# A change to a kernel

A Trainium2 kernel in Tile. Each change is traced through the code before it is run; then its result is given, and at the end why.

## The inputs

From the reference program:

~~~python
kernel_name = 'mk_xattn_ffn_d1_seqx_r4_11aa29'
~~~

The reference program's inputs, by name, type and shape:

~~~text
x: float32 [8, 512, 256]
ctx_2048: float32 [8, 512, 512]
mask_BxS2_fk1: float32 [8, 512]
L0_xattn_W_src: float32 [512, 512]
L0_xattn_b_src: float32 [512]
L0_xattn_W_tgt: float32 [256, 256]
L0_xattn_b_tgt: float32 [256]
L0_xattn_W_out: float32 [256, 512]
L0_xattn_b_out: float32 [256]
L0_ffn_gate_w: float32 [16, 256]
L0_ffn_w_gate: float32 [16, 256, 128]
L0_ffn_w_up: float32 [16, 256, 128]
L0_ffn_w_down: float32 [16, 128, 256]
L0_ffn_sw_gate: float32 [256, 128]
L0_ffn_sw_up: float32 [256, 128]
L0_ffn_sw_down: float32 [128, 256]
~~~

## The kernel

This version passes the check below. Lines that stand in the diff are not repeated here, as marked.

~~~python
import math
from contextlib import ExitStack
import concourse.bass as bass
import concourse.tile as tile
from concourse import mybir
from concourse.masks import make_identity
from concourse._compat import with_exitstack
F32 = mybir.dt.float32
F32R = mybir.dt.float32r
F16 = mybir.dt.float16
BF16 = mybir.dt.bfloat16
I32 = mybir.dt.int32
AF = mybir.ActivationFunctionType
ALU = mybir.AluOpType
AX = mybir.AxisListType
PSUM = bass.MemoryType.PSUM
DRAM = bass.MemoryType.DRAM
@with_exitstack
def kernel_body(
    ctx: ExitStack,
    tc: tile.TileContext,
    x: bass.AP,
    cx: bass.AP,
    mask: bass.AP,
    W_src: bass.AP,
    b_src: bass.AP,
    W_tgt: bass.AP,
    b_tgt: bass.AP,
    W_out: bass.AP,
    b_out: bass.AP,
    gate_w: bass.AP,
    w_gate: bass.AP,
    w_up: bass.AP,
    w_down: bass.AP,
    sw_gate: bass.AP,
    sw_up: bass.AP,
    sw_down: bass.AP,
    out: bass.AP,
):
    nc = tc.nc
    P = 128
    B, S, D = x.shape
    CS = cx.shape[2]
    NH = 8
    HD = D // NH
    NT = S // P
    KC = CS // P
    E, _, H = w_gate.shape
    NE = E + 1
    TOPK = 8
    SCALE = 1.0 / math.sqrt(HD)
# ... lines 52 to 61 stand in the diff
    ident = const.tile([P, P], F32, name="ident")
    make_identity(nc, ident)
    lsh = const.tile([P, 1], F32, name="lsh")
    nc.vector.memset(lsh, LSH)
    def rsqrt(dst, src, n, parts=P):
        half = small.tile([P, 8], F32, tag="rs_h", name="rs_h")[:parts, :n]
        tmp = small.tile([P, 8], F32, tag="rs_t", name="rs_t")[:parts, :n]
        itm = small.tile([P, 8], I32, tag="rs_i", name="rs_i")[:parts, :n]
        nc.vector.tensor_scalar(half, src, -0.5, None, ALU.mult)
        nc.vector.tensor_scalar(itm, src.bitcast(I32), 1, None, ALU.logical_shift_right)
        nc.vector.tensor_scalar(dst.bitcast(I32), itm, -1, 0x5F3759DF, ALU.mult, ALU.add)
        for _ in range(3):
            nc.vector.tensor_tensor(tmp, dst, dst, ALU.mult)
            nc.vector.tensor_tensor(tmp, tmp, half, ALU.mult)
            nc.vector.scalar_tensor_tensor(dst, tmp, 1.5, dst, ALU.add, ALU.mult)
    def ln_stats(xb):
        st = small.tile([P, NT, 6], F32, tag="ln_st", name="ln_st")
        mv = small.tile([P, NT, 2], F32, tag="ln_mv", name="ln_mv")
        ve = small.tile([P, NT], F32, tag="ln_ve", name="ln_ve")
        rs = small.tile([P, NT], F32, tag="ln_rs", name="ln_rs")
        for c in range(NT):
            nc.vector.bn_stats(st[:, c, :], xb[:, c, :])
            nc.vector.bn_aggr(mv[:, c, :], st[:, c, :])
        nc.vector.tensor_scalar(ve, mv[:, :, 1], EPS, None, ALU.add)
        rsqrt(rs, ve, NT)
        return mv, rs
    def split(hi, lo, src, hi_eng="act", lo_eng="dve"):
        if hi_eng == "act":
            nc.scalar.copy(hi, src)
        elif hi_eng == "dve":
            nc.vector.tensor_copy(hi, src)
        else:
            nc.gpsimd.tensor_scalar(hi, src, 1.0, None, ALU.mult)
        eng = nc.vector if lo_eng == "dve" else nc.gpsimd
        eng.tensor_tensor(lo, src, hi.bitcast(F32), ALU.subtract)
    def mm3(ps, lh, ll, rh, rl, start, stop):
        nc.tensor.matmul(ps, ll, rh, start=start, stop=False)
        nc.tensor.matmul(ps, lh, rl, start=False, stop=False)
        nc.tensor.matmul(ps, lh, rh, start=False, stop=stop)
    gwh = const.tile([P, 2, E], F32R, name="gwh")
# ... lines 102 to 116 stand in the diff
        return ap.tile([P, NT, D], F32, tag="n4", name=name, bufs=2)
    xt = {}
    cxt = {}
    def load_x(b):
        xt[b] = ap.tile([P, NT, D], F32, tag="x", name=f"x{b}", bufs=3)
# ... lines 122 to 131 stand in the diff
    wth = wpool.tile([P, 2, D], F32R, name="wth")
    wtl = wpool.tile([P, 2, D], F32R, name="wtl")
    woh = wpool.tile([P, 4, D], F32R, name="woh")
    wol = wpool.tile([P, 4, D], F32R, name="wol")
    bkc = wpool.tile([P, 2], F32, name="bkc")
# ... lines 137 to 171 stand in the diff
    def transposed(name, ins, n):
        ps = misc(name)
# ... lines 174 to 227 stand in the diff
        xn = n4(f"xn{b}")
        for c in range(NT):
            nc.vector.tensor_scalar(xn[:, c, :], xb[:, c, :], mv[:, c, 0:1], rs[:, c : c + 1], ALU.subtract, ALU.mult)
        xh = ap.tile([P, 2, S], F32R, tag="xh", name=f"xh{b}")
        xl = ap.tile([P, 2, S], F32R, tag="xl", name=f"xl{b}")
# ... lines 233 to 252 stand in the diff
        nc.sync.dma_start(mb, mask[b : b + 1, :].to_broadcast([P, S]))
        ps = misc(f"q{b}{m}")
        for k in range(2):
            mm3(ps, wth[:, k, m * P : (m + 1) * P], wtl[:, k, m * P : (m + 1) * P], s["xh"][:, k, :], s["xl"][:, k, :], k == 0, k == 1)
        nc.vector.scalar_tensor_tensor(mb, ps, bqc[:, m : m + 1], mb, ALU.add, ALU.mult)
# ... lines 258 to 269 stand in the diff
        for k in range(KC):
            mm3(ps, wsh[:, k, m * P : (m + 1) * P], wsl[:, k, m * P : (m + 1) * P], s["ch"][:, k, :], s["cl"][:, k, :], k == 0, k == KC - 1)
        kh = stage(f"kh{b}{m}")
# ... lines 273 to 285 stand in the diff
        for i in range(2):
            c = 2 * g + i
            for k in range(KC):
                mm3(ps[:, i * D : (i + 1) * D], s["ch"][:, k, c * P : (c + 1) * P], s["cl"][:, k, c * P : (c + 1) * P], wsh[:, k, D : 2 * D], wsl[:, k, D : 2 * D], k == 0, k == KC - 1)
        v3 = v3s[b % 2]
        pv = ps.rearrange("p (i h d) -> p i h d", i=2, h=NH)
        cs = slice(2 * g, 2 * g + 2)
        b1 = v3[:, cs, :, 0:HD]
        b2 = v3[:, cs, :, HD + 1 : 2 * HD + 1]
        b3 = v3[:, cs, :, 2 * HD + 1 : 3 * HD + 1]
        r1 = row(f"vr{b}{g}").rearrange("p (i h d) -> p i h d", i=2, h=NH)
        nc.scalar.copy(b1, pv)
# ... lines 298 to 306 stand in the diff
                for k in range(2):
# ... lines 308 to 362 stand in the diff
        nc.vector.reciprocal(r, oc[:, :, HD : HD + 1])
        t = ap.tile([P, NT, HD], F32, tag="ot", name=f"ot{b}{h}", bufs=2)
# ... lines 365 to 550 stand in the diff
    import numpy as _np
    import concourse.bacc as _bacc
    import concourse.tile as _tile
    from concourse import mybir as _mybir
    from concourse.bass_utils import run_bass_kernel_spmd as _run
    nc = _bacc.Bacc("TRN2", target_bir_lowering=False, num_devices=1)
    arrays, args = {}, []
    for name in _INS:
        a = _np.ascontiguousarray(inputs[name])
        if a.dtype.kind in "iu":
            a = a.astype(_np.int64)
        arrays[f"in_{name}_dram"] = a
        args.append(nc.dram_tensor(f"in_{name}_dram", a.shape, _mybir.dt.from_np(a.dtype), kind="ExternalInput").ap())
    for i, (shape, dtype) in enumerate(_OUTS):
        dt = _mybir.dt.from_np(_np.dtype(dtype))
        args.append(nc.dram_tensor(f"out_{i}_dram", shape, dt, kind="ExternalOutput").ap())
    with _tile.TileContext(nc) as tc:
        kernel_body(tc, *args)
    r = _run(nc, [arrays], core_ids=[0])
    got = tuple(r.results[0][f"out_{i}_dram"] for i in range(len(_OUTS)))
    return got[0]
~~~

## The check

Each version is built for the chip and then run in the instruction-level simulator with its race detector on. The run must end, and the outputs must be finite and agree with the reference within bounds. A version can fail by a data race, a semaphore race, a deadlock, NaN or inf, wrong values, a read of memory that it has not written, or a refusal by the build. The simulator fills memory that was never written with NaN and refuses most reads of bytes that still belong to an earlier tile. Tile gives a tile its slot at its first write; tiles of one tag take their slots in the order in which the code first writes them, while other ready work may be reordered; a deadlock over slots is found when the kernel is built.

## Change 1, to the kernel above

~~~diff
--- before.py
+++ after.py
@@ -52,10 +52,10 @@
     LSH = 10.0 * math.log(2.0)
     NEG = -1.0e30
     EPS = 1e-5
-    NSLOT = 8
     VW = 97
     WN = 1536
-    FB = 1
+    LEAD = 3
+    FB = 2
     const = ctx.enter_context(tc.tile_pool(name="const", bufs=1))
     dram = ctx.enter_context(tc.tile_pool(name="dram", bufs=2, space=DRAM))
     small = ctx.enter_context(tc.tile_pool(name="small", bufs=2))
@@ -102,15 +102,13 @@
     gwl = const.tile([P, 2, E], F32R, name="gwl")
     wpool = ctx.enter_context(tc.tile_pool(name="wpool", bufs=1))
     ap = ctx.enter_context(tc.tile_pool(name="ap", bufs=1))
-    psS = ctx.enter_context(tc.tile_pool(name="psS", bufs=2, space=PSUM))
-    pso = ctx.enter_context(tc.tile_pool(name="pso", bufs=1, space=PSUM))
-    psm = ctx.enter_context(tc.tile_pool(name="psm", bufs=1, space=PSUM))
+    psm = ctx.enter_context(tc.tile_pool(name="psm", bufs=4, space=PSUM))
     psy = ctx.enter_context(tc.tile_pool(name="psy", bufs=1, space=PSUM))
     psg = ctx.enter_context(tc.tile_pool(name="psgu", bufs=1, space=PSUM))
     def misc(name):
         return psm.tile([P, 512], F32, tag="misc", name=name)
     def row(name, dt=F32, parts=P):
-        return ap.tile([P, S], dt, tag="row", name=name, bufs=4)[:parts, :]
+        return ap.tile([P, S], dt, tag="row", name=name, bufs=2)[:parts, :]
     def stage(name):
         return ap.tile([P, S], F32R, tag="stage", name=name, bufs=4)
     def n4(name):
@@ -122,10 +120,13 @@
         nc.sync.dma_start(xt[b], x[b].rearrange("(c p) d -> p c d", p=P))
     def load_ctx(b):
         t = []
-        for g in range(2):
-            th = ap.tile([P, 2, CS], F32, tag="cx", name=f"cx{b}{g}", bufs=2)
-            nc.sync.dma_start(th, cx[b, g * 256 : (g + 1) * 256, :].rearrange("(c p) f -> p c f", p=P))
-            t += [th[:, 0, :], th[:, 1, :]]
+        for c in range(NT):
+            if b == 0 and c >= 2:
+                th = ap.tile([P, CS], F32, tag="p32", name=f"cx{b}{c}", bufs=3)
+            else:
+                th = ap.tile([P, CS], F32, tag="cx", name=f"cx{b}{c}", bufs=2)
+            nc.sync.dma_start(th, cx[b, c * P : (c + 1) * P, :])
+            t.append(th)
         cxt[b] = t
     wsh = wpool.tile([P, KC, 2 * D], F32R, name="wsh")
     wsl = wpool.tile([P, KC, 2 * D], F32R, name="wsl")
@@ -137,35 +138,31 @@
     bvc = wpool.tile([P, 2], F32, name="bvc")
     bqc = wpool.tile([P, 2], F32, name="bqc")
     bob = wpool.tile([P, D], F32, name="bob")
-    mrow = dram.tile([B, S], F32, name="mrow", bufs=1)
+    kscr = dram.tile([2 * B, 67, 4, S], F32, name="kscr", bufs=1)
+    qscr = dram.tile([2 * B, 65, 4, S], F32, name="qscr", bufs=1)
     wdr = dram.tile([NE, P, WN], F32, name="wdr", bufs=1)
-    load_x(0)
-    load_ctx(0)
     wt_n = ap.tile([P, 2, D], F32, tag="x", name="wt_n", bufs=3)
     nc.sync.dma_start(wt_n, W_tgt.rearrange("(c p) f -> p c f", p=P))
+    load_x(0)
     ws_n = []
     for g in range(2):
         t = n4(f"ws_n{g}").rearrange("p c d -> p (c d)").rearrange("p (c f) -> p c f", c=2)
         nc.sync.dma_start(t, W_src[g * 256 : (g + 1) * 256, :].rearrange("(c p) f -> p c f", p=P))
         ws_n += [t[:, 0, :], t[:, 1, :]]
-    wo_n = ap.tile([P, 2, 2 * D], F32, tag="x", name="wo_n", bufs=3)
-    nc.sync.dma_start(wo_n, W_out.rearrange("(c p) f -> p c f", p=P))
+    load_ctx(0)
+    m8 = row("m8", parts=B)
+    nc.sync.dma_start(m8, mask)
     with nc.allow_non_contiguous_dma("bias columns"):
+        nc.sync.dma_start(bqc, b_tgt.rearrange("(c p) -> p c", p=P))
         nc.sync.dma_start(bkc, b_src[0:D].rearrange("(c p) -> p c", p=P))
         nc.sync.dma_start(bvc, b_src[D : 2 * D].rearrange("(c p) -> p c", p=P))
-        nc.sync.dma_start(bqc, b_tgt.rearrange("(c p) -> p c", p=P))
-    nc.sync.dma_start(bob, b_out.unsqueeze(0).to_broadcast([P, D]))
-    m8 = row("m8", parts=B)
-    nc.sync.dma_start(m8, mask)
     nc.vector.tensor_scalar(m8, m8, 0.0, NEG, ALU.is_equal, ALU.mult)
-    nc.sync.dma_start(mrow, m8)
-    gw_n = row("gw_n", parts=E)[:, :D]
-    nc.sync.dma_start(gw_n, gate_w)
-    kst = [ap.tile([99, S], F32R, name=f"kst{i}") for i in range(NSLOT)]
-    qst = [ap.tile([99, S], F32R, name=f"qst{i}") for i in range(NSLOT)]
-    for i in range(NSLOT):
-        nc.gpsimd.memset(kst[i][96:99, :].bitcast(F32), 1.0)
-        nc.gpsimd.memset(qst[i][96:99, :].bitcast(F32), 1.0)
+    o16 = row("o16", parts=16)
+    nc.gpsimd.memset(o16, 1.0)
+    for g in range(2):
+        nc.sync.dma_start(kscr[:, 64].rearrange("(b g) j s -> b g j s", g=2)[:, g], m8.unsqueeze(1).to_broadcast([B, 4, S]))
+    nc.sync.dma_start(kscr[:, 65:67].rearrange("n r j s -> n (r j) s"), o16.unsqueeze(1).to_broadcast([16, 8, S]))
+    nc.sync.dma_start(qscr[:, 64], o16.unsqueeze(1).to_broadcast([16, 4, S]))
     v3s = [ap.tile([P, NT, NH, VW], BF16, name=f"v3_{i}") for i in range(2)]
     for i in range(2):
         nc.gpsimd.memset(v3s[i][:, :, :, HD : HD + 1], 1.0)
@@ -174,54 +171,67 @@
         for i, a in enumerate(ins):
             nc.tensor.transpose(ps[:, i * P : (i + 1) * P], a, ident)
         return ps[:, :n]
-    for ic in range(2):
-        ps = transposed(f"wtT{ic}", [wt_n[:, oc, ic * P : (ic + 1) * P] for oc in range(2)], D)
-        split(wth[:, ic, :], wtl[:, ic, :], ps)
-    for ic in range(KC):
-        ps = transposed(f"wsT{ic}", [ws_n[oc][:, ic * P : (ic + 1) * P] for oc in range(4)], 2 * D)
-        split(wsh[:, ic, :], wsl[:, ic, :], ps)
-    for ic in range(4):
-        ps = transposed(f"woT{ic}", [wo_n[:, oc, ic * P : (ic + 1) * P] for oc in range(2)], D)
-        split(woh[:, ic, :], wol[:, ic, :], ps)
-    onesf = row("onesf")[:, :P]
-    nc.vector.memset(onesf, 1.0)
-    bvf = row("bvf")[:, :D]
-    bvh = stage("bvh")[:, :D]
-    bvl = stage("bvl")[:, :D]
-    for c in range(2):
-        nc.vector.tensor_scalar(bvf[:, c * P : (c + 1) * P], onesf, bvc[:, c : c + 1], None, ALU.mult)
-    split(bvh, bvl, bvf)
-    psb = misc("psb")
-    for c in range(2):
-        mm3(psb[:, :D], bvh[:, c * P : (c + 1) * P], bvl[:, c * P : (c + 1) * P], woh[:, 2 + c, :], wol[:, 2 + c, :], c == 0, c == 1)
-    nc.vector.tensor_tensor(bob, psb[:, :D], bob, ALU.add)
-    gsq = row("gsq", parts=E)[:, :D]
-    gss = small.tile([E, 1], F32, name="gss")
-    grs = small.tile([E, 1], F32, name="grs")
-    nc.vector.tensor_tensor(gsq, gw_n, gw_n, ALU.mult)
-    nc.vector.tensor_reduce(gss, gsq, AX.X, ALU.add)
-    nc.vector.tensor_scalar(gss, gss, 1e-24, None, ALU.max)
-    rsqrt(grs, gss, 1, E)
-    nc.vector.tensor_scalar(gw_n, gw_n, grs, None, ALU.mult)
-    psgw = misc("psgw")
-    for c in range(2):
-        nc.tensor.transpose(psgw[:, c * E : (c + 1) * E], gw_n[:, c * P : (c + 1) * P], ident[:E, :E])
-    split(gwh.rearrange("p c e -> p (c e)"), gwl.rearrange("p c e -> p (c e)"), psgw[:, : 2 * E])
+    def setup_qk():
+        for ic in range(2):
+            ps = transposed(f"wtT{ic}", [wt_n[:, oc, ic * P : (ic + 1) * P] for oc in range(2)], D)
+            split(wth[:, ic, :], wtl[:, ic, :], ps)
+        for ic in range(KC):
+            ps = transposed(f"wsT{ic}", [ws_n[oc][:, ic * P : (ic + 1) * P] for oc in range(4)], 2 * D)
+            split(wsh[:, ic, :], wsl[:, ic, :], ps)
+    def setup_out():
+        wo_n = ap.tile([P, 2, 2 * D], F32, tag="x", name="wo_n", bufs=3)
+        nc.sync.dma_start(wo_n, W_out.rearrange("(c p) f -> p c f", p=P))
+        nc.sync.dma_start(bob, b_out.unsqueeze(0).to_broadcast([P, D]))
+        for ic in range(4):
+            ps = transposed(f"woT{ic}", [wo_n[:, oc, ic * P : (ic + 1) * P] for oc in range(2)], D)
+            split(woh[:, ic, :], wol[:, ic, :], ps)
+        onesf = ap.tile([P, S], F32, tag="p32", name="onesf", bufs=3)[:, :P]
+        nc.vector.memset(onesf, 1.0)
+        bvf = ap.tile([P, S], F32, tag="p32", name="bvf", bufs=3)[:, :D]
+        bvh = stage("bvh")[:, :D]
+        bvl = stage("bvl")[:, :D]
+        for c in range(2):
+            nc.vector.tensor_scalar(bvf[:, c * P : (c + 1) * P], onesf, bvc[:, c : c + 1], None, ALU.mult)
+        split(bvh, bvl, bvf)
+        psb = misc("psb")
+        for c in range(2):
+            mm3(psb[:, :D], bvh[:, c * P : (c + 1) * P], bvl[:, c * P : (c + 1) * P], woh[:, 2 + c, :], wol[:, 2 + c, :], c == 0, c == 1)
+        nc.vector.tensor_tensor(bob, psb[:, :D], bob, ALU.add)
+    def setup_gate():
+        gw_n = row("gw_n", parts=E)[:, :D]
+        nc.sync.dma_start(gw_n, gate_w)
+        gsq = row("gsq", parts=E)[:, :D]
+        gss = small.tile([E, 1], F32, name="gss")
+        grs = small.tile([E, 1], F32, name="grs")
+        nc.vector.tensor_tensor(gsq, gw_n, gw_n, ALU.mult)
+        nc.vector.tensor_reduce(gss, gsq, AX.X, ALU.add)
+        nc.vector.tensor_scalar(gss, gss, 1e-24, None, ALU.max)
+        rsqrt(grs, gss, 1, E)
+        nc.vector.tensor_scalar(gw_n, gw_n, grs, None, ALU.mult)
+        psgw = misc("psgw")
+        for c in range(2):
+            nc.tensor.transpose(psgw[:, c * E : (c + 1) * E], gw_n[:, c * P : (c + 1) * P], ident[:E, :E])
+        split(gwh.rearrange("p c e -> p (c e)"), gwl.rearrange("p c e -> p (c e)"), psgw[:, : 2 * E])
     def prep_w(e):
         sg, su, sd = (w_gate[e], w_up[e], w_down[e]) if e < E else (sw_gate, sw_up, sw_down)
-        raw = row(f"raw{e}")
-        r4 = raw.rearrange("p (k j h) -> p k j h", k=2, j=2)
-        rawd = row(f"rawd{e}")[:, :D]
+        raw = ap.tile([P, 768], F32, tag="raw", name=f"raw{e}", bufs=1)
+        r4 = raw[:, 0:512].rearrange("p (k j h) -> p k j h", k=2, j=2)
         nc.sync.dma_start(r4[:, :, 0, :], sg.rearrange("(k p) h -> p k h", p=P))
         nc.sync.dma_start(r4[:, :, 1, :], su.rearrange("(k p) h -> p k h", p=P))
-        nc.sync.dma_start(rawd, sd)
+        nc.sync.dma_start(raw[:, 512:768], sd)
         w = wtile(f"wp{e}")
-        split(w[:, 0:512], w[:, 512:1024], raw)
-        split(w[:, 1024:1280], w[:, 1280:1536], rawd)
-        nc.sync.dma_start(wdr[e], w.bitcast(F32))
+        split(w[0][:, 0:512], w[0][:, 512:1024], raw[:, 0:512])
+        split(w[1][:, 0:256], w[1][:, 256:512], raw[:, 512:768])
+        nc.sync.dma_start(wdr[e, :, 0:1024], w[0].bitcast(F32))
+        nc.sync.dma_start(wdr[e, :, 1024:1536], w[1].bitcast(F32))
+        return w
     def wtile(name):
-        return ap.tile([P, WN], F32R, tag="w", name=name, bufs=3)
+        wu = ap.tile([P, 1024], F32R, tag="wu", name=name + "u", bufs=3)
+        wd = ap.tile([P, 512], F32R, tag="wd", name=name + "d", bufs=3)
+        return wu, wd
     st = {}
+    def start(b):
+        st[b] = {}
     def prep_x(b):
         xb = xt[b]
         mv, rs = ln_stats(xb)
@@ -233,20 +243,20 @@
         for k in range(2):
             ps = transposed(f"xT{b}{k}", [xn[:, c, k * P : (k + 1) * P] for c in range(NT)], S)
             split(xh[:, k, :], xl[:, k, :], ps)
-        for c in range(NT):
-            nc.gpsimd.tensor_tensor(xb[:, c, :], xb[:, c, :], bob, ALU.add)
-        st[b] = {"xh": xh, "xl": xl}
-    def prep_ctx(b):
+        st[b]["xh"], st[b]["xl"] = xh, xl
+    def prep_ctx(b, c):
         t = cxt[b]
-        ch = ap.tile([P, KC, S], F32R, tag="ch", name=f"ch{b}")
-        cl = ap.tile([P, KC, S], F32R, tag="cl", name=f"cl{b}")
-        for c in range(NT):
+        if c == 0:
+            st[b]["ch"] = ap.tile([P, KC, S], F32R, tag="ch", name=f"ch{b}")
+            st[b]["cl"] = ap.tile([P, KC, S], F32R, tag="cl", name=f"cl{b}")
+        ch, cl = st[b]["ch"], st[b]["cl"]
+        if True:
             ps = transposed(f"cT{b}{c}", [t[c][:, k * P : (k + 1) * P] for k in range(KC)], S)
             p3 = ps.rearrange("p (k s) -> p k s", k=KC)
             split(ch[:, :, c * P : (c + 1) * P], cl[:, :, c * P : (c + 1) * P], p3)
-        st[b]["ch"], st[b]["cl"] = ch, cl
-    def slot(b, h):
-        return (b * NH + h) % NSLOT
+    def stack(b, h):
+        q, k = st[b][f"pair{h // 2}"]
+        return q[:, h % 2, :], k[:, h % 2, :]
     def proj_q(b, m):
         s = st[b]
         mb = row(f"mb{b}{m}")
@@ -258,12 +268,9 @@
         qh = stage(f"qh{b}{m}")
         ql = stage(f"ql{b}{m}")
         split(qh, ql, mb, "act", "pool")
-        for j in range(4):
-            sl = slot(b, 4 * m + j)
-            r = slice(j * HD, (j + 1) * HD)
-            nc.sync.dma_start(qst[sl][0:32, :].bitcast(F32), qh[r, :].bitcast(F32))
-            nc.sync.dma_start(qst[sl][32:64, :].bitcast(F32), qh[r, :].bitcast(F32))
-            nc.sync.dma_start(qst[sl][64:96, :].bitcast(F32), ql[r, :].bitcast(F32))
+        n = 2 * b + m
+        nc.sync.dma_start(qscr[n, 0:32].rearrange("r j s -> j r s"), qh.bitcast(F32))
+        nc.sync.dma_start(qscr[n, 32:64].rearrange("r j s -> j r s"), ql.bitcast(F32))
     def proj_k(b, m):
         s = st[b]
         ps = misc(f"k{b}{m}")
@@ -273,13 +280,19 @@
         kl = stage(f"kl{b}{m}")
         nc.scalar.activation(kh, ps, AF.Identity, bias=bkc[:, m : m + 1])
         nc.vector.scalar_tensor_tensor(kl, ps, bkc[:, m : m + 1], kh.bitcast(F32), ALU.add, ALU.subtract)
-        for j in range(4):
-            sl = slot(b, 4 * m + j)
-            r = slice(j * HD, (j + 1) * HD)
-            nc.sync.dma_start(kst[sl][0:32, :].bitcast(F32), kh[r, :].bitcast(F32))
-            nc.sync.dma_start(kst[sl][32:64, :].bitcast(F32), kl[r, :].bitcast(F32))
-            nc.sync.dma_start(kst[sl][64:96, :].bitcast(F32), kh[r, :].bitcast(F32))
-            nc.sync.dma_start(kst[sl][96:97, :].bitcast(F32), mrow[b : b + 1, :])
+        n = 2 * b + m
+        nc.sync.dma_start(kscr[n, 32:64].rearrange("r j s -> j r s"), kh.bitcast(F32))
+        nc.sync.dma_start(kscr[n, 0:32].rearrange("r j s -> j r s"), kl.bitcast(F32))
+    def load_pair(b, p):
+        n = 2 * b + p // 2
+        j = slice(2 * (p % 2), 2 * (p % 2) + 2)
+        q = ap.tile([99, 2, S], F32R, tag="qst", name=f"qst{b}{p}", bufs=3)
+        nc.sync.dma_start(q[0:32].bitcast(F32), qscr[n, 0:32, j])
+        nc.sync.dma_start(q[32:97].bitcast(F32), qscr[n, :, j])
+        k = ap.tile([99, 2, S], F32R, tag="kst", name=f"kst{b}{p}", bufs=3)
+        nc.sync.dma_start(k[0:32].bitcast(F32), kscr[n, 32:64, j])
+        nc.sync.dma_start(k[32:99].bitcast(F32), kscr[n, :, j])
+        st[b][f"pair{p}"] = (q, k)
     def proj_v(b, g):
         s = st[b]
         ps = misc(f"v{b}{g}")
@@ -298,9 +311,9 @@
         nc.vector.tensor_tensor(r1, pv, b1, ALU.subtract)
         nc.vector.tensor_copy(b2, r1)
         nc.gpsimd.tensor_tensor(b3, r1, b2, ALU.subtract)
-    def out_proj(b, nm, lh, ll, wk):
+    def out_proj(b, g, nm, lh, ll, wk):
         xb = xt[b]
-        for g in range(2):
+        if True:
             ps = misc(f"{nm}{b}{g}")
             for i in range(2):
                 c = 2 * g + i
@@ -308,55 +321,58 @@
                     mm3(ps[:, i * D : (i + 1) * D], lh[k][:, c * P : (c + 1) * P], ll[k][:, c * P : (c + 1) * P], woh[:, wk + k, :], wol[:, wk + k, :], k == 0, k == 1)
             xg = xb[:, 2 * g : 2 * g + 2, :].rearrange("p c d -> p (c d)")
             nc.vector.tensor_tensor(xg, ps, xg, ALU.add)
-    def xpart(b):
+    def xpart(b, g):
         s = st[b]
-        out_proj(b, "xo", [s["xh"][:, k, :] for k in range(2)], [s["xl"][:, k, :] for k in range(2)], 0)
-    def scores_max(b, h):
-        sl = slot(b, h)
-        if h % 4 == 0:
-            st[b][f"nm{h // 4}"] = small.tile([P, NT, 4], F32, tag="nm", name=f"nm{b}{h}")
-        nm = st[b][f"nm{h // 4}"]
+        for c in range(2 * g, 2 * g + 2):
+            nc.gpsimd.tensor_tensor(xt[b][:, c, :], xt[b][:, c, :], bob, ALU.add)
+        out_proj(b, g, "xo", [s["xh"][:, k, :] for k in range(2)], [s["xl"][:, k, :] for k in range(2)], 0)
+    def scores_max(b, h, c):
+        qs, ks = stack(b, h)
+        if h % 2 == 0 and c == 0:
+            st[b]["nm", h // 2] = small.tile([P, NT, 2], F32, tag="nm", name=f"nm{b}{h}")
+        nm = st[b]["nm", h // 2]
+        ps = misc(f"s1_{b}{h}{c}")
+        nc.tensor.matmul(ps, qs[0:97, c * P : (c + 1) * P], ks[0:97, :], start=True, stop=True)
+        nc.vector.tensor_reduce(nm[:, c, h % 2 : h % 2 + 1], ps, AX.X, ALU.max, negate=True)
+    def max_rows(b, p):
+        nm = st[b]["nm", p]
+        mx = small.tile([P, NT, 2, 2], F32R, tag="mx", name=f"mx{b}{p}")
+        nc.vector.tensor_copy(mx[:, :, 0, :], nm)
+        nc.vector.tensor_tensor(mx[:, :, 1, :], nm, mx[:, :, 0, :].bitcast(F32), ALU.subtract)
+        ps = misc(f"mT{b}{p}")
         for c in range(NT):
-            ps = psS.tile([P, S], F32, tag="s", name=f"s1_{b}{h}{c}")
-            nc.tensor.matmul(ps, qst[sl][0:97, c * P : (c + 1) * P], kst[sl][0:97, :], start=True, stop=True)
-            nc.vector.tensor_reduce(nm[:, c, h % 4 : h % 4 + 1], ps, AX.X, ALU.max, negate=True)
-    def max_rows(b, g):
-        nm = st[b][f"nm{g}"]
-        mx = small.tile([P, NT, 4, 2], F32R, tag="mx", name=f"mx{b}{g}")
-        nc.vector.tensor_copy(mx[:, :, :, 0], nm)
-        nc.vector.tensor_tensor(mx[:, :, :, 1], nm, mx[:, :, :, 0].bitcast(F32), ALU.subtract)
-        ps = misc(f"mT{b}{g}")
+            nc.tensor.transpose(ps[:4, c * P : (c + 1) * P], mx[:, c].rearrange("p j h -> p (j h)").bitcast(F32), ident)
+        mt = row(f"mt{b}{p}", F32, 4)
+        nc.scalar.copy(mt.bitcast(F32R), ps[:4, :])
+        ms = dram.tile([2, 2, S], F32, tag="ms", name=f"ms{b}{p}")
+        nc.sync.dma_start(ms.rearrange("j h s -> (j h) s"), mt)
+        nc.sync.dma_start(st[b][f"pair{p}"][0][97:99].bitcast(F32), ms)
+    def probs(b, h, c):
+        qs, ks = stack(b, h)
+        ps = misc(f"s2_{b}{h}{c}")
+        nc.tensor.matmul(ps, ks[0:99, c * P : (c + 1) * P], qs[0:99, :], start=True, stop=True)
+        p32 = ap.tile([P, S], F32, tag="p32", name=f"p32_{b}{h}{c}", bufs=3)
+        ph = ap.tile([P, S], F16, tag="ph", name=f"ph_{b}{h}{c}", bufs=6)
+        pl = ap.tile([P, S], F16, tag="pl", name=f"pl_{b}{h}{c}", bufs=6)
+        nc.scalar.activation(p32, ps, AF.Exp, bias=lsh, scale=SCALE)
+        nc.scalar.activation(ph, ps, AF.Exp, bias=lsh, scale=SCALE)
+        nc.gpsimd.tensor_tensor(pl, p32, ph, ALU.subtract)
+        st[b][h, c] = (ph, pl)
+    def attend(b, h, k):
+        s = st[b]
+        if k == 0:
+            s["po"] = psm.tile([P, NT, P], F32, tag="misc", name=f"o{b}{h}")
+        po = s["po"]
+        v3 = v3s[b % 2]
+        ph, pl = s.pop((h, k))
         for c in range(NT):
-            nc.tensor.transpose(ps[:8, c * P : (c + 1) * P], mx[:, c].rearrange("p h j -> p (h j)").bitcast(F32), ident)
-        mt = row(f"mt{b}{g}", F32, 8)
-        nc.scalar.copy(mt.bitcast(F32R), ps[:8, :])
-        for j in range(4):
-            nc.sync.dma_start(qst[slot(b, 4 * g + j)][97:99, :].bitcast(F32), mt[2 * j : 2 * j + 2, :])
-    def probs(b, h):
-        sl = slot(b, h)
-        P4 = []
-        for c in range(NT):
-            ps = psS.tile([P, S], F32, tag="s", name=f"s2_{b}{h}{c}")
-            nc.tensor.matmul(ps, kst[sl][0:99, c * P : (c + 1) * P], qst[sl][0:99, :], start=True, stop=True)
-            p32 = row(f"p32_{b}{h}{c}")
-            ph = ap.tile([P, S], F16, tag="ph", name=f"ph_{b}{h}{c}", bufs=6)
-            pl = ap.tile([P, S], F16, tag="pl", name=f"pl_{b}{h}{c}", bufs=6)
-            nc.scalar.activation(p32, ps, AF.Exp, bias=lsh, scale=SCALE)
-            nc.scalar.activation(ph, ps, AF.Exp, bias=lsh, scale=SCALE)
-            nc.gpsimd.tensor_tensor(pl, p32, ph, ALU.subtract)
-            P4.append((ph, pl))
-        return P4
-    def attend(b, h, P4):
-        s = st[b]
-        v3 = v3s[b % 2]
+            nc.tensor.matmul(po[:, c, 0:VW], ph[:, c * P : (c + 1) * P], v3[:, k, h, :], start=(k == 0 and c == 0), stop=False, skip_group_check=True)
+            nc.tensor.matmul(po[:, c, 0 : 2 * HD + 1], pl[:, c * P : (c + 1) * P], v3[:, k, h, 0 : 2 * HD + 1], start=False, stop=(k == NT - 1), skip_group_check=True)
+        if k < NT - 1:
+            return
         if h == 0:
             s["on"] = n4(f"on{b}")
         on = s["on"]
-        po = pso.tile([P, NT, P], F32, tag="o", name=f"o{b}{h}")
-        for k, (ph, pl) in enumerate(P4):
-            for c in range(NT):
-                nc.tensor.matmul(po[:, c, 0:VW], ph[:, c * P : (c + 1) * P], v3[:, k, h, :], start=(k == 0 and c == 0), stop=False, skip_group_check=True)
-                nc.tensor.matmul(po[:, c, 0 : 2 * HD + 1], pl[:, c * P : (c + 1) * P], v3[:, k, h, 0 : 2 * HD + 1], start=False, stop=(k == NT - 1), skip_group_check=True)
         oc = ap.tile([P, NT, VW], F32, tag="oc", name=f"oc{b}{h}", bufs=2)
         nc.scalar.copy(oc, po[:, :, 0:VW])
         r = small.tile([P, NT, 1], F32, tag="orc", name=f"orc{b}{h}")
@@ -365,186 +381,235 @@
         nc.vector.tensor_tensor(t, oc[:, :, HD + 1 : 2 * HD + 1], oc[:, :, 2 * HD + 1 : VW], ALU.add)
         nc.vector.tensor_tensor(t, t, oc[:, :, 0:HD], ALU.add)
         nc.vector.tensor_tensor(on[:, :, h * HD : (h + 1) * HD], t, r.to_broadcast([P, NT, HD]), ALU.mult)
-    def finish(b):
+    def finish_t(b, k):
         on = st[b]["on"]
-        oh, ol = [], []
-        for k in range(2):
-            ps = transposed(f"oT{b}{k}", [on[:, c, k * P : (k + 1) * P] for c in range(NT)], S)
-            oh.append(stage(f"oh{b}{k}"))
-            ol.append(stage(f"ol{b}{k}"))
-            split(oh[k], ol[k], ps)
-        out_proj(b, "oo", oh, ol, 2)
+        ps = transposed(f"oT{b}{k}", [on[:, c, k * P : (k + 1) * P] for c in range(NT)], S)
+        oh, ol = stage(f"oh{b}{k}"), stage(f"ol{b}{k}")
+        split(oh, ol, ps)
+        st[b]["oT", k] = (oh, ol)
+    def finish_o(b, g):
+        o = [st[b]["oT", k] for k in range(2)]
+        out_proj(b, g, "oo", [o[0][0], o[1][0]], [o[0][1], o[1][1]], 2)
     fs = {}
     def ffn_prep(b):
-        xb = xt[b]
-        mv, rs = ln_stats(xb)
-        xf = n4(f"xf{b}")
-        for c in range(NT):
-            nc.vector.tensor_scalar(xf[:, c, :], xb[:, c, :], mv[:, c, 0:1], rs[:, c : c + 1], ALU.subtract, ALU.mult)
-        fh = ap.tile([P, 2, S], F32R, tag="fh", name=f"fh{b}", bufs=FB)
-        fl = ap.tile([P, 2, S], F32R, tag="fl", name=f"fl{b}", bufs=FB)
-        for k in range(2):
-            ps = transposed(f"fT{b}{k}", [xf[:, c, k * P : (k + 1) * P] for c in range(NT)], S)
-            split(fh[:, k, :], fl[:, k, :], ps)
-        ss = small.tile([P, NT], F32, tag="ss", name=f"ss{b}")
-        rn = small.tile([P, NT], F32, tag="rn", name=f"rn{b}")
-        nc.vector.tensor_tensor(ss, rs, rs, ALU.mult)
-        nc.vector.scalar_tensor_tensor(ss, ss, float(D), mv[:, :, 1], ALU.mult, ALU.mult)
-        nc.vector.tensor_scalar(ss, ss, 1e-24, None, ALU.max)
-        rsqrt(rn, ss, NT)
-        lg = misc(f"lg{b}")[:, : NT * E].rearrange("p (c e) -> p c e", c=NT)
-        for c in range(NT):
+        d = {}
+        def norm():
+            xb = xt[b]
+            d["mv"], d["rs"] = ln_stats(xb)
+            d["xf"] = n4(f"xf{b}")
+            for c in range(NT):
+                nc.vector.tensor_scalar(d["xf"][:, c, :], xb[:, c, :], d["mv"][:, c, 0:1], d["rs"][:, c : c + 1], ALU.subtract, ALU.mult)
+        def trans(k):
+            if k == 0:
+                d["fh"] = ap.tile([P, 2, S], F32R, tag="fh", name=f"fh{b}", bufs=FB)
+                d["fl"] = ap.tile([P, 2, S], F32R, tag="fl", name=f"fl{b}", bufs=FB)
+            ps = transposed(f"fT{b}{k}", [d["xf"][:, c, k * P : (k + 1) * P] for c in range(NT)], S)
+            split(d["fh"][:, k, :], d["fl"][:, k, :], ps)
+        def xnorm():
+            ss = small.tile([P, NT], F32, tag="ss", name=f"ss{b}")
+            d["rn"] = small.tile([P, NT], F32, tag="rn", name=f"rn{b}")
+            nc.vector.tensor_tensor(ss, d["rs"], d["rs"], ALU.mult)
+            nc.vector.scalar_tensor_tensor(ss, ss, float(D), d["mv"][:, :, 1], ALU.mult, ALU.mult)
+            nc.vector.tensor_scalar(ss, ss, 1e-24, None, ALU.max)
+            rsqrt(d["rn"], ss, NT)
+        def logits():
+            lt = misc(f"lt{b}")
             for k in range(2):
-                mm3(lg[:, c, :], fh[:, k, c * P : (c + 1) * P], fl[:, k, c * P : (c + 1) * P], gwh[:, k, :], gwl[:, k, :], k == 0, k == 1)
-        sc = small.tile([P, NT, E], F32, tag="sc", name=f"sc{b}")
-        nc.vector.tensor_tensor(sc, lg, rn.unsqueeze(2).to_broadcast([P, NT, E]), ALU.mult)
-        nc.scalar.activation(sc, sc, AF.Tanh, scale=0.5)
-        nc.vector.tensor_scalar(sc, sc, 0.5, 0.5, ALU.mult, ALU.add)
-        t8 = small.tile([P, NT, TOPK], F32, tag="t8", name=f"t8{b}")
-        rep = small.tile([P, NT, E], F32, tag="rep", name=f"rep{b}")
-        for c in range(NT):
-            nc.vector.max(t8[:, c, :], sc[:, c, :])
-            nc.vector.match_replace(rep[:, c, :], t8[:, c, :], sc[:, c, :], 0.0)
-        sm = small.tile([P, NT], F32, tag="sm", name=f"sm{b}")
-        nc.vector.tensor_reduce(sm, t8, AX.X, ALU.add)
-        nc.vector.tensor_scalar(sm, sm, 2.0, None, ALU.mult)
-        nc.vector.reciprocal(sm, sm)
-        nc.vector.tensor_tensor(sc, sc, rep, ALU.subtract)
-        nc.vector.tensor_tensor(sc, sc, sm.unsqueeze(2).to_broadcast([P, NT, E]), ALU.mult)
-        pc = misc(f"gT{b}")
-        for c in range(NT):
-            nc.tensor.transpose(pc[:E, c * P : (c + 1) * P], sc[:, c, :], ident)
-        ct = row(f"ct{b}", parts=E)
-        nc.scalar.copy(ct, pc[:E, :])
-        cd = dram.tile([E, S], F32, tag="cd", name=f"cd{b}")
-        nc.sync.dma_start(cd, ct)
-        fs[b] = [fh, fl, cd, None, None]
-    def up(b, e):
-        fh, fl, cd = fs[b][:3]
-        w = wtile(f"w{b}_{e}")
-        nc.sync.dma_start(w.bitcast(F32), wdr[e])
+                mm3(lt[:E, :], gwh[:, k, :], gwl[:, k, :], d["fh"][:, k, :], d["fl"][:, k, :], k == 0, k == 1)
+            ls = row(f"ls{b}", parts=E)
+            nc.scalar.copy(ls, lt[:E, :])
+            d["ls"] = ls
+        def route():
+            lg = misc(f"lg{b}")[:, : NT * E].rearrange("p (c e) -> p c e", c=NT)
+            for c in range(NT):
+                nc.tensor.transpose(lg[:, c, :], d["ls"][:, c * P : (c + 1) * P], ident[:E, :E])
+            sc = small.tile([P, NT, E], F32, tag="sc", name=f"sc{b}")
+            d["sc"] = sc
+            nc.vector.tensor_tensor(sc, lg, d["rn"].unsqueeze(2).to_broadcast([P, NT, E]), ALU.mult)
+            nc.scalar.activation(sc, sc, AF.Tanh, scale=0.5)
+            nc.vector.tensor_scalar(sc, sc, 0.5, 0.5, ALU.mult, ALU.add)
+            t8 = small.tile([P, NT, TOPK], F32, tag="t8", name=f"t8{b}")
+            rep = small.tile([P, NT, E], F32, tag="rep", name=f"rep{b}")
+            for c in range(NT):
+                nc.vector.max(t8[:, c, :], sc[:, c, :])
+                nc.vector.match_replace(rep[:, c, :], t8[:, c, :], sc[:, c, :], 0.0)
+            sm = small.tile([P, NT], F32, tag="sm", name=f"sm{b}")
+            nc.vector.tensor_reduce(sm, t8, AX.X, ALU.add)
+            nc.vector.tensor_scalar(sm, sm, 2.0, None, ALU.mult)
+            nc.vector.reciprocal(sm, sm)
+            nc.vector.tensor_tensor(sc, sc, rep, ALU.subtract)
+            nc.vector.tensor_tensor(sc, sc, sm.unsqueeze(2).to_broadcast([P, NT, E]), ALU.mult)
+        def spread():
+            pc = misc(f"gT{b}")
+            for c in range(NT):
+                nc.tensor.transpose(pc[:E, c * P : (c + 1) * P], d["sc"][:, c, :], ident)
+            ct = row(f"ct{b}", parts=E)
+            nc.scalar.copy(ct, pc[:E, :])
+            cd = dram.tile([E, S], F32, tag="cd", name=f"cd{b}")
+            nc.sync.dma_start(cd, ct)
+            fs[b] = [d["fh"], d["fl"], cd, None, None, {}]
+        return [norm, lambda: trans(0), lambda: trans(1), logits, xnorm, route, spread]
+    order = [E] + list(range(E))
+    def up_g(b, e):
+        f = fs[b]
+        fh, fl, cd = f[:3]
+        if b == 0:
+            w = prep_w(e)
+        else:
+            w = wtile(f"w{b}_{e}")
+            nc.scalar.dma_start(w[0].bitcast(F32), wdr[e, :, 0:1024])
+            nc.scalar.dma_start(w[1].bitcast(F32), wdr[e, :, 1024:1536])
+        cb = None
         if e < E:
             cb = ap.tile([P, S], F32, tag="cb", name=f"cb{b}_{e}", bufs=3)
             nc.sync.dma_start(cb, cd[e : e + 1, :].to_broadcast([P, S]))
         g = psg.tile([P, S], F32, tag="g", name=f"g{b}_{e}")
-        u = psg.tile([P, S], F32, tag="u", name=f"u{b}_{e}")
-        for j, ps in ((0, g), (1, u)):
-            for k in range(2):
-                o = (2 * k + j) * H
-                mm3(ps, w[:, o : o + H], w[:, 512 + o : 512 + o + H], fh[:, k, :], fl[:, k, :], k == 0, k == 1)
-        a = ap.tile([P, S], F32, tag="act", name=f"act{b}_{e}", bufs=3)
+        for k in range(2):
+            o = 2 * k * H
+            mm3(g, w[0][:, o : o + H], w[0][:, 512 + o : 512 + o + H], fh[:, k, :], fl[:, k, :], k == 0, k == 1)
+        a = ap.tile([P, S], F32, tag="act", name=f"act{b}_{e}", bufs=2)
         nc.scalar.activation(a, g, AF.Tanh, scale=0.5)
         nc.vector.scalar_tensor_tensor(a, a, 1.0, g, ALU.add, ALU.mult)
         if e < E:
             nc.gpsimd.tensor_tensor(a, a, cb, ALU.mult)
+        f[4] = (w, a)
+    def up_u(b, e):
+        f = fs[b]
+        fh, fl = f[:2]
+        w, a = f[4]
+        u = psg.tile([P, S], F32, tag="u", name=f"u{b}_{e}")
+        for k in range(2):
+            o = (2 * k + 1) * H
+            mm3(u, w[0][:, o : o + H], w[0][:, 512 + o : 512 + o + H], fh[:, k, :], fl[:, k, :], k == 0, k == 1)
+        if e < E:
             nc.vector.tensor_tensor(a, u, a, ALU.mult)
         else:
             nc.vector.scalar_tensor_tensor(a, a, 0.5, u, ALU.mult, ALU.mult)
         hh = ap.tile([P, S], F32R, tag="hh", name=f"hh{b}_{e}", bufs=2)
         hl = ap.tile([P, S], F32R, tag="hl", name=f"hl{b}_{e}", bufs=2)
         split(hh, hl, a, "act", "dve")
-        return w, hh, hl
-    def down(b, e, w, hh, hl):
-        y = fs[b][3]
-        for c in range(NT):
+        f[5][e] = (w, hh, hl)
+    def down(b, e, q):
+        f = fs[b]
+        if e == order[0] and q == 0:
+            f[3] = psy.tile([P, NT, D], F32, tag="y", name=f"y{b}")
+        y = f[3]
+        w, hh, hl = f[5][e]
+        for c in range(2 * q, 2 * q + 2):
             cs = slice(c * P, (c + 1) * P)
             o = y[:, c, :]
-            nc.tensor.matmul(o, hl[:, cs], w[:, 1024:1280], start=(e == 0 and c % 2 == 0), stop=False, skip_group_check=True)
-            nc.tensor.matmul(o, hh[:, cs], w[:, 1280:1536], start=False, stop=False, skip_group_check=True)
-            nc.tensor.matmul(o, hh[:, cs], w[:, 1024:1280], start=False, stop=(e == NE - 1), skip_group_check=True)
-    def expert(b, e):
-        f = fs[b]
-        if e == 0:
-            f[3] = psy.tile([P, NT, D], F32, tag="y", name=f"y{b}")
-        cur = (b, e, *up(b, e))
-        if f[4] is not None:
-            down(*f[4])
-        f[4] = cur
-        if e == NE - 1:
-            down(*cur)
+            nc.tensor.matmul(o, hl[:, cs], w[1][:, 0:256], start=(e == order[0] and c % 2 == 0), stop=False, skip_group_check=True)
+            nc.tensor.matmul(o, hh[:, cs], w[1][:, 256:512], start=False, stop=False, skip_group_check=True)
+            nc.tensor.matmul(o, hh[:, cs], w[1][:, 0:256], start=False, stop=(e == order[-1]), skip_group_check=True)
+        if e == order[-1]:
             xb = xt[b]
-            for c in range(0, NT, 2):
-                nc.vector.tensor_tensor(xb[:, c : c + 2, :], f[3][:, c : c + 2, :], xb[:, c : c + 2, :], ALU.add)
-            nc.sync.dma_start(out[b].rearrange("(c p) d -> p c d", p=P), xb)
-    units = [(b, e) for b in range(B) for e in range(NE)]
-    done = [0]
-    def experts(n, last):
+            nc.vector.tensor_tensor(xb[:, 2 * q : 2 * q + 2, :], y[:, 2 * q : 2 * q + 2, :], xb[:, 2 * q : 2 * q + 2, :], ALU.add)
+            if q == 1:
+                nc.sync.dma_start(out[b].rearrange("(c p) d -> p c d", p=P), xb)
+    seq = [(b, e) for b in range(B) for e in order]
+    pos = [0]
+    def ffn_units(n, flush=False):
+        us = []
         for _ in range(n):
-            if done[0] < len(units) and units[done[0]][0] <= last:
-                expert(*units[done[0]])
-                done[0] += 1
+            i = pos[0]
+            if i >= len(seq):
+                break
+            us.append(lambda t=seq[i]: up_g(*t))
+            us.append(lambda t=seq[i]: up_u(*t))
+            if seq[i][1] != order[0]:
+                us.append(lambda t=seq[i - 1]: down(*t, 0))
+                us.append(lambda t=seq[i - 1]: down(*t, 1))
+            pos[0] += 1
+            if seq[i][1] == order[-1]:
+                us.append(lambda t=seq[i]: down(*t, 0))
+                us.append(lambda t=seq[i]: down(*t, 1))
+        return us
+    def merge(*lists):
+        m = []
+        for n, l in enumerate(lists):
+            m += [((i + 0.5) / len(l), n, i, f) for i, f in enumerate(l)]
+        for *_, f in sorted(m, key=lambda t: t[:3]):
+            f()
+    N = B * NH
+    def attn_units(i):
+        b, h = divmod(i, NH)
+        nb = b + 1
+        us = []
+        j = i + LEAD
+        for c in range(NT):
+            if i < N:
+                us.append(lambda c=c: probs(b, h, c))
+            if j < N:
+                us.append(lambda c=c: scores_max(j // NH, j % NH, c))
+            if 0 < i <= N:
+                us.append(lambda c=c: attend(*divmod(i - 1, NH), c))
+        if j < N and j % 2 == 1:
+            us.append(lambda: max_rows(j // NH, j % NH // 2))
+        return us
+    def side_units(i):
+        b, h = divmod(i, NH)
+        nb = b + 1
+        us = []
+        if i % 2 == 0 and LEAD < i + 4 < N:
+            us.append(lambda: load_pair((i + 4) // NH, (i + 4) % NH // 2))
+        if b > 0:
+            if h == 0:
+                us += [lambda: finish_t(b - 1, 0), lambda: finish_t(b - 1, 1)]
+                us += [lambda: finish_o(b - 1, 0), lambda: finish_o(b - 1, 1)]
+            elif h == 1:
+                us += ffn_prep(b - 1)
+        if nb < B:
+            if h == 2:
+                us += [lambda: start(nb), lambda: load_x(nb)]
+                us += [lambda c=c: prep_ctx(nb, c) for c in range(2)]
+                us += [lambda: prep_x(nb)]
+            elif h == 3:
+                us += [lambda c=c: prep_ctx(nb, c) for c in range(2, 4)]
+                us += [lambda: proj_k(nb, 0), lambda: proj_q(nb, 0)]
+                if nb + 1 < B:
+                    us.append(lambda: load_ctx(nb + 1))
+            elif h == 5:
+                us += [lambda: proj_k(nb, 1), lambda: proj_q(nb, 1)]
+            elif h == 6:
+                us += [lambda: proj_v(nb, 0), lambda: proj_v(nb, 1)]
+            elif h == 7:
+                us += [lambda: xpart(nb, 0), lambda: xpart(nb, 1)]
+        return us
+    start(0)
+    setup_qk()
     prep_x(0)
-    prep_ctx(0)
+    for c in range(NT):
+        prep_ctx(0, c)
     proj_q(0, 0)
     proj_k(0, 0)
+    load_pair(0, 0)
+    load_pair(0, 1)
+    proj_q(0, 1)
+    proj_k(0, 1)
+    load_pair(0, 2)
     proj_v(0, 0)
+    for c in range(NT):
+        scores_max(0, 0, c)
     proj_v(0, 1)
-    load_x(1)
+    for c in range(NT):
+        scores_max(0, 1, c)
+    max_rows(0, 0)
     load_ctx(1)
-    xpart(0)
-    for h in range(4):
-        scores_max(0, h)
-    max_rows(0, 0)
-    pend = None
-    we = 0
-    for b in range(B):
-        nb = b + 1 < B
-        for h in range(NH):
-            if h == 0:
-                proj_q(b, 1)
-                proj_k(b, 1)
-            cur = (b, h, probs(b, h))
-            if pend is not None:
-                attend(*pend)
-            pend = cur
-            if h == 0:
-                if b > 0:
-                    finish(b - 1)
-                    if b > 1:
-                        experts(NE, b - 2)
-                    ffn_prep(b - 1)
-            elif h == 1:
-                scores_max(b, 4)
-                scores_max(b, 5)
-            elif h == 2:
-                scores_max(b, 6)
-                scores_max(b, 7)
-                max_rows(b, 1)
-            if nb:
-                if h == 2:
-                    st[b + 1] = {}
-                    prep_x(b + 1)
-                elif h == 3:
-                    prep_ctx(b + 1)
-                    if b + 2 < B:
-                        load_x(b + 2)
-                        load_ctx(b + 2)
-                elif h == 4:
-                    proj_q(b + 1, 0)
-                    proj_k(b + 1, 0)
-                elif h == 5:
-                    proj_v(b + 1, 0)
-                    scores_max(b + 1, 0)
-                    scores_max(b + 1, 1)
-                elif h == 6:
-                    scores_max(b + 1, 2)
-                    scores_max(b + 1, 3)
-                    max_rows(b + 1, 0)
-                    proj_v(b + 1, 1)
-                elif h == 7:
-                    xpart(b + 1)
-            if b == 0:
-                for _ in range(3 if h == 0 else 2):
-                    if we < NE:
-                        prep_w(we)
-                        we += 1
-            else:
-                experts(3 if h == 1 else 2, b - 1)
-    attend(*pend)
-    finish(B - 1)
-    experts(NE, B - 2)
-    ffn_prep(B - 1)
-    experts(NE, B - 1)
+    for c in range(NT):
+        scores_max(0, 2, c)
+    for i in range(N + 2):
+        b, h = divmod(i, NH)
+        if i < NH + 2:
+            fu = {2: [setup_out], 3: [lambda: xpart(0, 0), lambda: xpart(0, 1)], 5: [setup_gate]}.get(i, [])
+        else:
+            fu = ffn_units(3 if h == 4 else 2)
+        a, d = attn_units(i), side_units(i)
+        if h == 0 and i > 0:
+            merge(a, fu[: len(fu) // 2])
+            merge(d, fu[len(fu) // 2 :])
+        else:
+            merge(a, d, fu)
+    merge(ffn_units(len(seq)))
 _INS = ['x', 'ctx_2048', 'mask_BxS2_fk1', 'L0_xattn_W_src', 'L0_xattn_b_src', 'L0_xattn_W_tgt', 'L0_xattn_b_tgt', 'L0_xattn_W_out', 'L0_xattn_b_out', 'L0_ffn_gate_w', 'L0_ffn_w_gate', 'L0_ffn_w_up', 'L0_ffn_w_down', 'L0_ffn_sw_gate', 'L0_ffn_sw_up', 'L0_ffn_sw_down']
 _OUTS = [((8, 512, 256), 'float32')]
 def kernel(**inputs):
~~~

### Trace

1. The diff, hunk by hunk.
- Constants: `NSLOT` goes, `LEAD = 3` arrives, `FB` goes from 1 to 2 (tags fh, fl).
- Pools: `psS` and `pso` go, `psm` gets 4 banks; tag row drops from 4 to 2 slots.
- `load_ctx`: four [P, CS] tiles, tag cx with 2 slots; two of b=0's use tag p32.
- Setup: DRAM tiles `kscr`, `qscr` replace `mrow` and the resident stacks; setup becomes functions.
- `prep_w`, `wtile`: tags raw, wu, wd.
- `prep_x` no longer adds `bob`; `prep_ctx` goes by chunk; `stack` and `load_pair` use tags qst, kst with 3 slots.
- `proj_q`, `proj_k` write DRAM scratch; `xpart` adds `bob`, per half.
- `scores_max`, `max_rows`, `probs`, `attend` are cut finer; `po` moves to tag misc.
- `ffn_prep`, `up_g`, `up_u`, `down` are cut into units; `merge` interleaves them.

2. PSUM. misc takes 4 banks, y is 4*256*4 = 4096 B = 2 banks, g and u take one each. The sum is 8, which is the count the Trainium skill's PSUM page gives per partition. It fits.

3. SBUF, bytes per partition, for the tags of `ap`: x 12288, n4 8192, row 4096, stage 8192, cx 4096, p32 6144, xh+xl 8192, ch+cl 16384, qst+kst 24576, v3 12416, raw 3072, wu+wd 18432, ph+pl 12288, oc 3104, ot 1024, fh+fl 16384, cb 6144, act 4096, hh+hl 8192. That is 177312. The old set: x 12288, n4 8192, row 8192, stage 8192, cx 8192, xh+xl 8192, ch+cl 16384, stacks 32768, v3 12416, w 18432, ph+pl 12288, oc 3104, ot 1024, fh+fl 8192, cb 6144, act 6144, hh+hl 8192 = 178336. The new set is 1024 B smaller, `wpool` is unchanged, and nm and mx shrink. Space closes.

4. Contents of the stacks. `q[0:32]` gets qh; `q[32:97]` gets scratch rows 0..64, so rows 32..63 are qh, 64..95 ql, 96 ones. `k[0:32]` gets kh; `k[32:99]` gets rows 0..66: kl, kh, mask at 96, ones at 97 and 98. Rows 97:99 of q come from `max_rows`. Row products pair as before: qh·kh, qh·kl, ql·kh. Every row has a writer.

5. Scratch DMA: `qscr[n, 0:32].rearrange("r j s -> j r s")` is [4, 32, 512] against qh [128, 512]. Both hold 65536 elements in the same order (partition j*32+r). Whether the builder takes unequal ranks is not in the printed lines; nothing rests on it here.

6. Does `load_pair` double up? At i=0, `LEAD < i + 4` is 3 < 4, so pair 2 of b=0 is loaded again. The first copy has no reader, so it can be released after its writes; `scores_max(0, 4, c)` at i=1 takes the new tuple. Pair 3 at i=2 finds pair 0 finished at i=1. Only wasteful.

7. ph and pl, 6 slots: `probs` of head i adds one before `attend` of head i-1 frees one, so at most 5 are live. The misc tile `po` holds one bank of 4 through its four calls. Neither blocks by itself.

8. FFN schedule. Units per i from 10 to 17 are 2,2,3,2,2,2,2,2 = 17 (the old loop's 17 `prep_w` trips fit NE = 17). Batch 0 thus ends at i=17, before `load_x(3)` at i=18 and before y1. fh1 is written at i=17 while fh0 is live; FB = 2 covers it. Batch 6 ends at i=65 and the final merge handles batch 7. This closes.

9. Row tag with 2 slots: gw_n and gsq are the only pair live together inside one unit; ls lives from `logits` to `route` at i=8b+9, odd, where no mt is made. It closes.

10. Tag xh has one slot: `ap.tile([P, 2, S], F32R, tag="xh", name=f"xh{b}")` in a pool with `bufs=1`. Who still reads xh0 when xh1 is first written? `prep_x(1)` is the last side unit at i=2 (h == 2, nb = 1). `xpart(0, 0)` and `xpart(0, 1)` are in the dictionary under key 3, so they come at i=3. Both read `s["xh"][:, k, :]` of batch 0. The split that writes xh1 must therefore be held until the matmuls of `xpart(0, 1)` have run. Is that only a delay? Other ready work may go ahead, so it depends on what lies between.

11. i=3, merged by (index+0.5)/length:
- side list of 5: `prep_ctx(1,2)` 0.1, `prep_ctx(1,3)` 0.3, `proj_k(1,0)` 0.5, `proj_q(1,0)` 0.7, `load_ctx(2)` 0.9. Since i is odd, no `load_pair` joins.
- fu list of 2: `xpart(0,0)` 0.25, `xpart(0,1)` 0.75.

So `proj_q(1,0)` is traced before `xpart(0,1)`.

12. `proj_q(1, 0)` does `ps = misc(f"q{b}{m}")`, and its first write is the matmul reading `s["xh"][:, k, :]` of batch 1. `xpart(0, 1)` reaches `ps = misc(f"{nm}{b}{g}")`, also tag misc. Tiles of one tag are first written in code order, so xo01 cannot be written before q10. The chain:
- q10's first matmul needs xh1 written;
- xh1 needs the slot of xh0;
- xh0 is released after the matmuls of `xpart(0, 1)`;
- those write xo01, which comes after q10 in tag misc.

That is a closed cycle. Do four banks open it? No, because the order of first writes holds however many banks are free. The xT10 and xT11 tiles waiting to be split only take two of them as well.

13. Do later batches show it? For nb = 2, `xpart(1, *)` is at h == 7 of b = 0 (i=7) and `prep_x(2)` is at i=10, so the slot is free. Only batch 0 has its xpart moved behind the next `prep_x`.

14. Weighing. Stacks, PSUM, space and the FFN schedule hold. The xh/misc cycle at i=3 does not depend on timing, since it follows from one slot and the traced order, so the scheduler should find no next instruction for it. The open rank question in step 5 is only possible; the cycle is certain on the stated slot rules. The forecast is a deadlock over slots, reported when the kernel is built.

Verdict before the run: it deadlocks (chance of passing: 7 in 100).

### Result

The version deadlocked.

~~~text
DeadlockException: Deadlock detected!
Tile xh1_788 (needed by I-795, InstTensorCopy from kernel.py::90) is waiting for a slot of tag 'xh' of pool 'ap' (bufs=1); all of that tag's slots are held by xh0_203.
Tile x3_3944 (needed by I-3945, InstDMACopy from kernel.py::120) is waiting for a slot of tag 'x' of pool 'ap' (bufs=3); all of that tag's slots are held by x0_102, x1_643, x2_1948.
Tile cx22_972 (needed by I-973, InstDMACopy from kernel.py::128) is waiting for a slot of tag 'cx' of pool 'ap' (bufs=2); all of that tag's slots are held by cx20_968, cx21_970.
Tile kst10_1042 (needed by I-1043, InstDMACopy from kernel.py::293) is waiting for a slot of tag 'kst' of pool 'ap' (bufs=3); all of that tag's slots are held by kst01_293, kst02_489, kst03_617.
Tile raw3_2381 (needed by I-2382, InstDMACopy from kernel.py::219) is waiting for a slot of tag 'raw' of pool 'ap' (bufs=1); all of that tag's slots are held by raw2_2262.
Tile wp2u_2266 (needed by I-2268, InstTensorCopy from kernel.py::90) is waiting for a slot of tag 'wu' of pool 'ap' (bufs=3); all of that tag's slots are held by wp0u_1954, wp16u_1895, wp1u_2144.
Tile wp2d_2267 (needed by I-2270, InstTensorCopy from kernel.py::90) is waiting for a slot of tag 'wd' of pool 'ap' (bufs=3); all of that tag's slots are held by wp0d_1955, wp16d_1896, wp1d_2145.
If the tiles on a line above must be live at the same time, raise bufs= for their tag or give some of them another tag.
  line 632, in kernel: with _tile.TileContext(nc) as tc:
~~~

## Trying a fix

Steps 10 to 12 found this. In the message, xh1_788 waits for the one slot of tag xh, held by xh0_203; the other lines likely follow from it. Both `xpart(0, ...)` units must be traced after `setup_out` but before `prep_x(1)`, without adding a slot.

~~~diff
--- before.py
+++ after.py
@@ -601,5 +601,5 @@
         b, h = divmod(i, NH)
         if i < NH + 2:
-            fu = {2: [setup_out], 3: [lambda: xpart(0, 0), lambda: xpart(0, 1)], 5: [setup_gate]}.get(i, [])
+            fu = {2: [setup_out, lambda: xpart(0, 0), lambda: xpart(0, 1)], 5: [setup_gate]}.get(i, [])
         else:
             fu = ffn_units(3 if h == 4 else 2)
~~~

At i=2 the three setup units get keys 0.167, 0.5 and 0.833, and `prep_x(1)`, last of six side units, gets 0.917. So xh0 has its last reader before xh1 is written. Space is unchanged. `wo_n` now precedes `x1` in tag x, with x0 at most three live. The cx, kst, w and x tags recount without a cycle. What remains is a race or a value fault that the deadlock hid, less likely than a pass. Chance of passing: 83 in 100.

The patched version passed the check.

The run bears out the cause: with one line changed, which puts both `xpart(0, ...)` units at i=2, the build ends and the check passes; it was not run on a chip. The patch cures the order and keeps one slot. It gives up the xpart units' place at i=3. "must be traced" before `prep_x(1)` is too strong: the cycle of step 12 asks only that `xpart(0, 1)` precede `proj_q(1, 0)`. That the other message lines follow stays likely, not traced singly.

## Why change 1 failed

The deciding rule comes from the text of the check: a tile gets its slot at its first write, and tiles of one tag are first written in code order. The first kernel met no such cycle under it: it called `xpart(0)` before its main loop and `proj_q(0, 1)` at h == 0, so batch 0's reads of `xh` all stood ahead of the next `prep_x`.

On a chip. The build stops while the instructions are being ordered, so no program exists and nothing reaches a chip.

The trace in hindsight. The forecast was right. Steps 10 to 12 decided it, and they hold. The message confirms the `xh` holder and waiter but prints no line for tag `misc`; there `proj_q(1, 0)` waits for data, not for a slot. Step 13 holds too: `xpart(1, *)` comes at i=7 and `prep_x(2)` at i=10.

The sums of step 3 recount to 177312 and 178336 bytes, and the FFN units of step 8 from i=10 to i=17 to 17.

Step 5 left open whether the builder takes the scratch DMAs of unequal rank. The patched version keeps those lines, so its pass settles that for this check. The double `load_pair` of step 6 also stays in the patched version, which passes with it.

To carry over. When a change reschedules the last readers of a tile, place them against the first write of the later tile that needs its slot; with one slot, that is the next tile of the tag. Then check whether those readers, or anything they wait for, need a first write in another tag that stands behind a first write waiting, directly or through other work, for the new tile. Work out the merged positions by number.
